# A change to a kernel

A Trainium2 kernel in raw Bass. Each change is traced through the code before it is run; then its result is given, and at the end why.

## The inputs

The reference program's inputs, by name, type and shape:

~~~text
L0_attn_hidden_states: float32 [16, 256, 128]
L0_attn_Wq: float32 [128, 128]
L0_attn_bq: float32 [128]
L0_attn_Wk: float32 [128, 128]
L0_attn_bk: float32 [128]
L0_attn_Wv: float32 [128, 128]
L0_attn_bv: float32 [128]
L0_attn_Wfq: float32 [128, 128]
L0_attn_bfq: float32 [128]
L0_attn_Wfk: float32 [128, 128]
L0_attn_bfk: float32 [128]
L0_ffn_norm_scale: float32 [128]
L0_ffn_gate_w: float32 [32, 128]
L0_ffn_gate_b: float32 [32]
L0_ffn_w1: float32 [32, 256, 128]
L0_ffn_b1: float32 [32, 256]
L0_ffn_w2: float32 [32, 128, 128]
L0_ffn_b2: float32 [32, 128]
~~~

## The kernel

This version passes the check below. Parts that the changes do not touch are left out, as marked.

~~~python
from contextlib import ExitStack
import concourse.bass as bass
from concourse import mybir
P = 128
H = 128
NTOK = 4096
NTILE = NTOK // P
NCHUNK = 2
CT = NTILE // NCHUNK
NE = 32
TOPK = 4
PAIRS = CT * TOPK
GT = 4
EW = 3 * H
ST = -(-(CT * TOPK + NE - 1) // (2 * GT)) * 2 * GT
NG = ST // GT
GW = GT * H
SLOTS = ST * P
NB = CT // 2
NHEAD = 16
HD = H // NHEAD
EPS = 1e-5
LIMIT = 7.0
NPHASE = 2 * NCHUNK
NRG = CT // GT
CG = 4
NCG = CT // CG
KVW = H + NHEAD
NGF = NCHUNK * NG
SCALAR_TILES = [t for t in range(CT) if t % GT < GT // 2]
VECTOR_TILES = [t for t in range(CT) if t % GT >= GT // 2]
COMB_A = NG + 4
CTA = 10
COMB_B = 2
CTB = 4
STORE_LAG = 5
NIDLE = 18
ALU = mybir.AluOpType
ACT = mybir.ActivationFunctionType
F32 = mybir.dt.float32
BF16 = mybir.dt.bfloat16
I32 = mybir.dt.int32
U32 = mybir.dt.uint32
X_AXIS = mybir.AxisListType.X
def sweep(eng, lead, n, tail, body, cut=None, late=None, steps=2):
    for k in range(lead):
        body(k, k % 2, k // 2)
    for first, stop, run in ((lead, cut or n, body), (cut or n, n, late)):
        if first < stop:
            assert (stop - first) % steps == 0 and first % 2 == 0
            with eng.Fori(0, (stop - first) // steps) as i:
                for j in range(steps):
                    run(i * steps + (first + j), j % 2, i * (steps // 2) + (first + j) // 2)
    for k in range(n, n + tail):
        (late or body)(k, k % 2, k // 2)
def live(k, lag, n):
    return not isinstance(k, int) or 0 <= k - lag < n
def wait_count(eng, sem, count):
    if not isinstance(count, int) or count > 0:
        eng.wait_ge(sem, count)
def build(nc, x, wq, bq, wk, bk, wvT, bv, wfqT, bfq, wfkT, bfk,
          nscale, gwT, gate_b, w12T, b1, b2, out, xs, ys):
    with ExitStack() as ctx:
        def sb(name, shape, dt=F32):
            return ctx.enter_context(nc.sbuf_tensor(name, shape, dt))
        def sem(name):
            return ctx.enter_context(nc.semaphore(name))
        X = sb("X", [P, NTILE * H])
        U = sb("U", [P, NTILE * H])
        W = sb("W", [P, NE * EW])
        YG = sb("YG", [P, PAIRS, H])
        xrow = sb("xrow", [P, 2, GW])
        xT = sb("xT", [P, 2, GW])
        glulin = sb("glulin", [P, 2, 2, GW])
        glu, lin = glulin[:, 0], glulin[:, 1]
        swish = sb("swish", [P, 2, GW])
        hid = sb("hid", [P, 2, GW])
        hidT = sb("hidT", [P, 2, GW])
        yrow = sb("yrow", [P, 2, GW])
        ident = sb("ident", [P, P])
        centre = sb("centre", [P, P])
        overH = sb("overH", [3, P], BF16)
        before = sb("before", [P, P], BF16)
# ... lines 84 to 156 left out
        PS = ctx.enter_context(nc.psum_tensor("PS", [P, 8, 512], F32))
        TP = [PS[:, 0, :], PS[:, 1, :]]
        H1 = [PS[:, 2:4, :].rearrange("p a n -> p (a n)"), PS[:, 4:6, :].rearrange("p a n -> p (a n)")]
        HT = PS[:, 6, :]
        YP = PS[:, 7, :]
        LOG = [PS[:, 2, 0:GT * NE], PS[:, 5, 0:GT * NE]]
        RANK = PS[:, 3, :]
        CNT = PS[0:NE, 4, 0:1]
        SPAN = PS[0:NE, 4, 2:3]
        BASE = PS[:, 4, 4:4 + NE]
        EID = PS[0:1, 4, 64:64 + ST]
        EXPERT = PS[:, 7, 384:384 + NE]
        WTOP = [PS[:, 5, 256 + c * PAIRS:256 + (c + 1) * PAIRS] for c in range(NCHUNK)]
        KV = PS[:, 6, 0:H + 2]
        CTX = PS[:, 7, 0:2 * KVW].rearrange("p (a n) -> p a n", a=2)
# ... lines 172 to 191 left out
        base_done = sem("base_done")
        weighted = sem("weighted")
        b2_turned = sem("b2_turned")
        b2_copied = sem("b2_copied")
        b2_done = sem("b2_done")
        b2_added = sem("b2_added")
        uT_done = sem("uT_done")
        tT_done = sem("tT_done")
        logits_done = sem("logits_done")
        top_done = sem("top_done")
        topi_done = sem("topi_done")
        dlog_ready = sem("dlog_ready")
        elog_ready = sem("elog_ready")
        mask_ready = sem("mask_ready")
        tsum_ready = sem("tsum_ready")
        counted = sem("counted")
        ntiles_ready = sem("ntiles_ready")
        spans_done = sem("spans_done")
        ended_ready = sem("ended_ready")
        eid_done = sem("eid_done")
        rows_ready = sem("rows_ready")
        route_done = sem("route_done")
        scattered = [sem(f"scattered{c}") for c in range(NCHUNK)]
        xrow_loaded = [sem(f"xrow_loaded{r}") for r in range(2)]
        turned = sem("turned")
        xT_ready = sem("xT_ready")
        multiplied = sem("multiplied")
        glu_ready = sem("glu_ready")
        lin_ready = sem("lin_ready")
        swish_ready = sem("swish_ready")
        hid_ready = sem("hid_ready")
        hidT_ready = sem("hidT_ready")
        yrow_ready = sem("yrow_ready")
        yrow_stored = [sem(f"yrow_stored{r}") for r in range(2)]
        gathered = [sem(f"gathered{r}") for r in range(2)]
        combined = sem("combined")
        fold_done = sem("fold_done")
        fold_copied = sem("fold_copied")
        bias_ready = sem("bias_ready")
        centre_ready = sem("centre_ready")
        shift_done = sem("shift_done")
        w_ready = sem("w_ready")
        b1_spread = sem("b1_spread")
        arow_ready = sem("arow_ready")
        aT_ready = sem("aT_ready")
        qkv_turned = sem("qkv_turned")
        nmax_ready = sem("nmax_ready")
        esm_ready = sem("esm_ready")
        v_copied = sem("v_copied")
        qT_ready = sem("qT_ready")
# ... lines 242 to 250 left out
        out_v = out.rearrange("(g t p) h -> g p t h", t=CG, p=P)
        xs_v = [a.rearrange("(g p q) h -> g p (q h)", p=P, q=GT) for a in xs]
        ys_v = [a.rearrange("(g p q) h -> g p (q h)", p=P, q=GT) for a in ys]
        ZN = 8 * H
        zero = YG[:, 0:8, :].rearrange("p (o a) h -> p o (a h)", o=1)
        ZW = PAIRS // 2 * H
        NZ = SLOTS * H // (P * ZW)
        assert NZ * P * ZW == SLOTS * H
        NROUTER, NB12, NATTN, NW = 3, 3 + TOPK, 7 + 3, 1
        NCONST = 20
        def w1_pair(k):
            return W[:, bass.ds(k * (2 * EW), 2 * EW)].rearrange("p (e n) -> p e n", n=EW)[:, :, 0:2 * H]
        block = ctx.enter_context(nc.Block())
        @block.sync
        def _(sp):
            for g in range(NRG):
                t = slice(g * GT, (g + 1) * GT)
                sp.dma_start(X[:, g * GW:(g + 1) * GW].rearrange("p (t h) -> p t h", h=H), x_v[0][:, t])\
                    .then_inc(x_loaded[g], 16)
            sp.dma_start(scale_col[:], nscale).then_inc(router_loaded, 16)
            sp.dma_start(gw[:], gwT).then_inc(router_loaded, 16)
            sp.dma_start(gb_f[:], gate_b.partition_broadcast(96)).then_inc(router_loaded, 16)
            for r in range(3):
                sp.dma_start(b1_f[NE * r:NE * r + NE, :], b1).then_inc(b_loaded, 16)
            for k in range(TOPK):
                sp.dma_start(b2_s[NE * k:NE * k + NE, :], b2).then_inc(b_loaded, 16)
            sp.wait_ge(zero_ready, 1)
            for c in range(NCHUNK):
                for z in range(NZ):
                    sp.dma_start(xs[c].rearrange("(z p a) h -> z p (a h)", z=NZ, p=P)[z]
                                 .rearrange("p (o n) -> p o n", n=ZN), zero.broadcast_to([P, ZW // ZN, ZN]))\
                        .then_inc(filled[c], 16)
                if c == 0:
                    for d in range(1, NCHUNK):
                        sp.dma_start(X[:, d * CT * H:(d + 1) * CT * H].rearrange("p (t h) -> p t h", h=H),
                                     x_v[d]).then_inc(x_rest_loaded, 16)
                    sp.dma_start(W[:], w12T).then_inc(w_loaded, 16)
                    for dst, src in ((wq_s, wq), (wk_s, wk), (wfq_s, wfqT), (wfk_s, wfkT)):
                        sp.dma_start(dst[:], src).then_inc(attn_loaded, 16)
                    sp.dma_start(qkvW[:, 2 * H:3 * H], wvT).then_inc(attn_loaded, 16)
                    sp.dma_start(bqk_s[:, 0:1], bq).then_inc(attn_loaded, 16)
                    sp.dma_start(bqk_s[:, 1:2], bk).then_inc(attn_loaded, 16)
                    for n, src in enumerate((bfq, bfk, bv)):
                        sp.dma_start(abias_f[:, n * H:(n + 1) * H], src.partition_broadcast(96)).then_inc(attn_loaded, 16)
            sp.wait_ge(bias_ready, 2)
            for q in range(3):
                sp.dma_start(b1_3[q:q + 1, :].rearrange("o (e n) -> o e n", n=2 * H), b1_p[NE * q:NE * q + NE, :])\
                    .then_inc(b1_spread, 16)
            def experts(f):
                def load(c, k, r):
                    t0 = f * (NGF + 3) + c * NG
                    wait_count(sp, turned, k + (t0 - 4 if c == 0 and isinstance(k, int) and k < 2 else t0 - 1))
                    sp.dma_start(xrow[:, r, :], xs_v[c][bass.ds(k, 1)].rearrange("g p n -> (g p) n"))\
                        .then_inc(xrow_loaded[r], 16)
                def store(c, k, r):
                    sp.wait_ge(yrow_ready, k + (f * NGF + c * NG + 1))
                    sp.dma_start(ys_v[c][bass.ds(k, 1)].rearrange("g p n -> (g p) n"), yrow[:, r, :])\
                        .then_inc(yrow_stored[r], 16)
                lead = STORE_LAG + 1
                for c in range(NCHUNK):
                    sp.wait_ge(scattered[c], 16 * PAIRS * (f + 1))
                    for k in range(lead):
                        load(c, k, k % 2)
                        if k >= STORE_LAG:
                            store(c, k - STORE_LAG, (k - STORE_LAG) % 2)
                        elif c:
                            store(c - 1, NG - STORE_LAG + k, (NG - STORE_LAG + k) % 2)
                    with sp.Fori(0, (NG - lead) // 2) as i:
                        for r in range(2):
                            load(c, i * 2 + (lead + r), r)
                            store(c, i * 2 + (lead + r - STORE_LAG), (r + STORE_LAG) % 2)
                for k in range(NG - STORE_LAG, NG):
                    store(NCHUNK - 1, k, k % 2)
            for f in range(2):
                experts(f)
            for c in range(NCHUNK):
                for g in range(NCG):
                    sp.wait_ge(b2_added, NCHUNK + c + 1)
                    done = PAIRS * (NCHUNK + c) + CG * TOPK * (g + 1)
                    sp.wait_ge(combined, done - TOPK if done == PAIRS * NPHASE else done)
                    t = c * CT + g * CG
                    n = CG - 1 if t + CG == NTILE else CG
                    sp.dma_start(out_v[c * NCG + g][:, 0:n], X[:, t * H:(t + n) * H].rearrange("p (t h) -> p t h", h=H))\
                        .then_inc(out_stored, 16)
            sp.wait_ge(combined, PAIRS * NPHASE)
            sp.dma_start(out_v[NTILE // CG - 1][:, CG - 1], X[:, (NTILE - 1) * H:NTILE * H]).then_inc(out_stored, 16)
            sp.wait_ge(out_stored, 16 * (NCHUNK * NCG + 1))
        @block.gpsimd
        def _(pool):
            made = [0]
            def step(ins):
                made[0] += 1
                ins.then_inc(const_step, 1)
# ... lines 344 to 396 left out
            def keep_to_experts(f, c, i):
                k, part = divmod((36 * i + (2750 if c else -50)) // 10, 10)
                if k < 1:
                    return
                if part >= 7 and k < NGF:
                    pool.wait_ge(xT_ready, f * NGF + k + 1)
                elif part >= 5 and k >= 3:
                    pool.wait_ge(hidT_ready, f * NGF + k - 2)
                elif part >= 2:
                    pool.wait_ge(turned, f * (NGF + 3) + k + 1)
                elif k > 1:
                    pool.wait_ge(multiplied, f * (NGF + 2) + k - 1)
            def keep_to_front(i):
                if 20 <= i < 32 and (i - 20) % 3 == 0:
# ... lines 411 to 438 left out
            def keep_to_b2(i):
                if i == 16:
                    pool.wait_ge(b2_copied, 4 * NCHUNK)
                elif i == 20 or i == 24:
                    pool.wait_ge(b2_done, NCHUNK + (i - 16) // 4)
            def scatter(ph):
                c = ph % NCHUNK
                pool.wait_ge(u_done, CT // 2 * (ph + 1))
                pool.wait_ge(u2_done, CT // 2 * (ph + 1))
                pool.wait_ge(rows_ready, CT * ph + (GT if ph else 1))
                if ph < NCHUNK:
                    pool.wait_ge(filled[c], 16 * NZ)
# ... lines 451 to 467 left out
            def gather(ph):
                c = ph % NCHUNK
                for r in range(2):
                    pool.wait_ge(yrow_stored[r], 16 * (NG // 2) * (ph + 1))
                if ph == 0:
                    for d in range(NCHUNK):
                        pool.wait_ge(filled[d], 16 * NZ)
                for t in range(CT):
# ... lines 476 to 478 left out
                    for k in range(TOPK):
                        if c == 0:
                            keep_to_experts(ph // NCHUNK, 1, t * TOPK + k)
                        elif ph == 1:
                            keep_to_attention(0, t * TOPK + k)
                        else:
                            keep_to_b2(t * TOPK + k)
                        i = c * PAIRS + t * TOPK + k
                        pool.indirect_dma_start(
                            out=YG[:, t * TOPK + k, :], out_offset=None,
                            in_=ys[c], in_offset=bass.IndirectOffsetOnAxis(ap=row[:, i:i + 1], axis=0),
                        ).then_inc(gathered[t % 2], 16)
            for f in range(2):
# ... lines 492 to 496 left out
        def _(act):
            a = nc.scalar
            def normalise(n):
                act.wait_ge(var_ready, n + 1)
                a.activation(vq[:], vq[:], ACT.Sqrt).then_inc(std_ready, 1)
            def route(ph, n):
# ... lines 503 to 505 left out
                if ph >= NCHUNK:
                    act.wait_ge(scattered[c], 16 * PAIRS * (ph // NCHUNK))
                def rows(first, stop):
                    for t in SCALAR_TILES[first:stop]:
                        i = (c * CT + t) * H
                        a.activation(U[:, i:i + H], X[:, i:i + H], ACT.Identity, scale=rs[:, CT + t:CT + t + 1],
                                     bias=nshift[:, t:t + 1]).then_inc(u_done, 1)
                rows(0, GT)
                if ph == 0:
                    act.wait_ge(router_loaded, 16 * NROUTER)
                for q in range(NRG):
                    Q = ph * NRG + q
                    act.wait_ge(uT_done, Q + 1)
                    wait_count(act, logits_done, Q - 1)
                    a.activation(tT[:, q % 2, :], TP[q % 2], ACT.Copy, scale=scale_col[:, 0:1]).then_inc(tT_done, 1)
                    if q == 0:
                        rows(GT, CT // 2)
                act.wait_ge(res_ready, ph + 1)
                for t in range(CT):
                    xt = X[:, (c * CT + t) * H:(c * CT + t + 1) * H]
                    if t in SCALAR_TILES:
                        act.wait_ge(u_done, CT // 2 * ph + SCALAR_TILES.index(t) + 1)
                    else:
                        act.wait_ge(u2_done, CT // 2 * ph + VECTOR_TILES.index(t) + 1)
                    a.activation(xt, xt, ACT.Identity, scale=bscale[:, t:t + 1], bias=bshift[:, t:t + 1])\
                        .then_inc(base_done, 1)
                act.wait_ge(dlog_ready, ph + 1)
                a.activation(elog[:], dlog[:], ACT.Exp).then_inc(elog_ready, 1)
            def experts(f):
                g0, t0, m0 = f * NGF, f * (NGF + 3), f * (NGF + 2)
                def step(k, r, m):
                    s = 1 - r
                    if live(k, 4, NGF):
                        act.wait_ge(multiplied, k + (m0 - 1))
                        wait_count(act, yrow_stored[r], (m + (g0 // 2 - 2)) * 16)
                        a.activation(yrow[:, r, :], YP, ACT.Copy).then_inc(yrow_ready, 1)
                    if live(k, 2, NGF):
                        act.wait_ge(glu_ready, k + (g0 - 1))
                        wait_count(act, hid_ready, k + (g0 - 3))
                        a.activation(swish[:, r, :], glu[:, r, :], ACT.Gelu_apprx_sigmoid).then_inc(swish_ready, 1)
                    if live(k, 3, NGF):
                        act.wait_ge(turned, k + (t0 + 1))
                        wait_count(act, multiplied, k + (m0 - 2))
                        a.activation(hidT[:, s, :], HT, ACT.Copy).then_inc(hidT_ready, 1)
                    if live(k, 0, NGF):
                        act.wait_ge(turned, k + (t0 + 1))
                        wait_count(act, multiplied, k + (m0 - 1))
                        a.activation(xT[:, r, :], TP[r], ACT.Copy, bias=1.0).then_inc(xT_ready, 1)
                sweep(act, 8, NGF, 4, step, steps=4)
            def attention(c, n):
                n0, a0, b0 = c * NB, c * (NB + 2), c * (NB + 1)
                normalise(n)
                act.wait_ge(norm_ready, n + 1)
                def norm_rows(k, s):
                    wait_count(act, qkv_turned, k + (a0 - 1))
                    for i in range(2):
                        t = k * 2 + i
                        a.activation(arow[:, s, i * H:(i + 1) * H], X[:, bass.ds((t + c * CT) * H, H)], ACT.Identity,
                                     scale=rs[:, bass.ds(t, 1)], bias=nshift[:, bass.ds(t, 1)]).then_inc(arow_ready, 1)
                def step(k, r, m):
                    s = 1 - r
                    if live(k, -1, NB):
                        norm_rows(k + 1, s)
                    if live(k, 0, NB):
                        act.wait_ge(qkv_turned, k + (a0 + 1))
                        a.activation(aT[:, r, :], PS[:, 0, 0:2 * H], ACT.Copy).then_inc(aT_ready, 1)
                    if live(k, 2, NB):
                        act.wait_ge(qkv_turned, k + (a0 + 1))
                        wait_count(act, ctx_kv_done, k + (b0 - 2))
                        a.activation(qT[:, r, :], PS[:, 1, 0:2 * H], ACT.Copy).then_inc(qT_ready, 1)
                    if live(k, 1, NB):
                        act.wait_ge(nmax_ready, k + n0)
                        wait_count(act, ctx_kv_done, k + (b0 - 2))
                        for i in range(4):
                            a.activation(esm[:, s, i, :], PS[:, 2 + 2 * s + i // 2, (i % 2) * H:(i % 2 + 1) * H], ACT.Exp,
                                         bias=nmax[:, s, i:i + 1], accum_out=ssum[:, s, i:i + 1]).then_inc(esm_ready, 1)
                    if c == 0 and live(k, 1, NB):
                        act.wait_ge(srec_ready, k + n0)
                        for i in range(2):
                            a.activation(vext[:, s, i, 0:H], PS[:, 2 + 2 * s + i, 2 * H:3 * H], ACT.Copy,
                                         scale=vext[:, s, i, H:H + 1]).then_inc(v_copied, 1)
# ... lines 587 to 590 left out
            def shifted_w1(k, r, m):
                act.wait_ge(shift_done, k + 1)
                a.activation(w1_pair(k), TP[r].rearrange("p (e n) -> p e n", e=2), ACT.Copy).then_inc(w_ready, 1)
            sweep(act, 0, NE // 2, 0, shifted_w1)
            def add_b2(f):
                for c in range(NCHUNK):
                    act.wait_ge(b2_turned, f * NCHUNK + c + 1)
                    for i in range(2):
                        a.activation(weightsT[c][i], PS[:, 2 * i:2 * i + 2, :].rearrange("p b n -> p (b n)"), ACT.Copy)\
                            .then_inc(b2_copied, 1)
# ... lines 601 to 608 left out
        def _(dve):
            v = nc.vector
            linked = [0]
            def link(ins):
                linked[0] += 1
                ins.then_inc(chain, 1)
                dve.wait_ge(chain, linked[0])
            def stats(t, c):
                v.bn_stats(st[:, bass.ds(t * 6, 6)], X[:, bass.ds(t * H, H)]).then_inc(stats_done[c], 1)
            def normalise(c, done, n, rows):
                dve.wait_ge(stats_done[c], CT * done)
                s6 = st[:, c * CT * 6:(c + 1) * CT * 6].rearrange("p (t s) -> p s t", s=6)
# ... lines 621 to 633 left out
            def route(ph, n, between=None):
# ... lines 635 to 652 left out
                for q in range(NRG):
                    Q = ph * NRG + q
# ... lines 655 to 699 left out
                def begins(first, stop):
                    link(v.tensor_tensor(RANK[:, first * NE:stop * NE].rearrange("p (t e) -> p t e", e=NE),
                                         RANK[:, first * NE:stop * NE].rearrange("p (t e) -> p t e", e=NE),
                                         base[:].rearrange("p (o e) -> p o e", o=1)
                                         .broadcast_to([P, stop - first, NE]), ALU.add))
                def slots(first, stop):
                    n = stop - first
                    pr = slice(first * TOPK, stop * TOPK)
                    ch = chosen[:, (c * CT + first) * TOPK * NE:(c * CT + stop) * TOPK * NE]
                    pl = place[:, first * TOPK * NE:stop * TOPK * NE]
                    link(v.tensor_tensor(pl.rearrange("p (t k e) -> p t k e", k=TOPK, e=NE),
                                         ch.rearrange("p (t k e) -> p t k e", k=TOPK, e=NE),
                                         RANK[:, first * NE:stop * NE].rearrange("p (t o e) -> p t o e", o=1, e=NE)
                                         .broadcast_to([P, n, TOPK, NE]), ALU.mult))
                    with nc.allow_low_precision(reason="one integer and zeros"):
                        link(v.tensor_reduce(pos[:, pr], pl.rearrange("p (t e) -> p t e", e=NE), X_AXIS, ALU.add))
                def slots_to_rows(first, stop):
                    pr = slice(first * TOPK, stop * TOPK)
                    linked[0] += 1
                    v.tensor_scalar(pos_a[:, pr], pos[:, pr], P - 1, None, ALU.bitwise_and).then_inc(chain, 1)
                    link(v.tensor_scalar(pos_b[:, pr], pos[:, pr], 7, GT - 1, ALU.logical_shift_right, ALU.bitwise_and))
                    link(v.scalar_tensor_tensor(pos_a[:, pr], pos_a[:, pr], float(GT - 1), pos[:, pr], ALU.mult, ALU.add))
                    v.scalar_tensor_tensor(row[:, c * PAIRS + first * TOPK:c * PAIRS + stop * TOPK], pos_b[:, pr],
                                           float(1 - P), pos_a[:, pr], ALU.mult, ALU.add).then_inc(rows_ready, stop - first)
                def tile_experts():
                    dve.wait_ge(eid_done, ph + 1)
                    v.tensor_scalar(eid[:, c * ST:(c + 1) * ST], EID, float(NE - 1), float(EW), ALU.min, ALU.mult)\
                        .then_inc(route_done, 1)
                def end():
                    v.tensor_scalar(ended[:], slot_no[:], span[:, 0:1], None, ALU.is_ge).then_inc(ended_ready, 1)
                def rows(first, stop):
                    slots(first, stop)
                    slots_to_rows(first, stop)
                if c == NCHUNK - 1:
                    end()
                    begins(0, CT)
                    tile_experts()
                    rows(0, GT)
                elif ph == 0:
                    begins(0, 1)
                    rows(0, 1)
                    begins(1, CT)
                    rows(1, GT)
                    end()
                    tile_experts()
                else:
                    begins(0, GT)
                    rows(0, GT)
                    end()
                    begins(GT, CT)
                    tile_experts()
                def weights():
                    dve.wait_ge(elog_ready, ph + 1)
                    el = elog[:].rearrange("p (t k) -> p t k", k=TOPK)
                    link(v.tensor_reduce(esum[:], el, X_AXIS, ALU.add))
                    link(v.reciprocal(erec[:], esum[:]))
                    link(v.scalar_tensor_tensor(wtop[:, c * PAIRS:(c + 1) * PAIRS].rearrange("p (t k) -> p t k", k=TOPK),
                                                el, 0.5, erec[:].rearrange("p (t o) -> p t o", o=1).broadcast_to(tk),
                                                ALU.mult, ALU.mult))
                return slots, slots_to_rows, weights
            def split(src, rest, dst):
                link(v.tensor_copy(dst[:], src[:]))
                link(v.tensor_tensor(rest[:], src[:], dst[:], ALU.subtract))
                for q in (1, 2):
                    link(v.tensor_copy(dst[NE * q:NE * q + NE, :], rest[NE * q:NE * q + NE, :]))
                link(v.tensor_tensor(rest[64:96, :], rest[64:96, :], dst[64:96, :], ALU.subtract))
                v.tensor_copy(dst[64:96, :], rest[64:96, :]).then_inc(bias_ready, 1)
            class Combine:
                def __init__(self, t, r, m, c, f):
                    self.t, self.r, self.m, self.c, self.f, self.ph = t, r, m, c, f, f * NCHUNK + c
                def add(self, j):
                    t, base = self.t, PAIRS * self.ph
                    if j == 0:
                        dve.wait_ge(gathered[self.r], (self.m + (self.ph * CT // 2 + 1)) * (16 * TOPK))
                    else:
                        dve.wait_ge(combined, t * TOPK + (base + j))
                    xt = X[:, bass.ds(t * H + self.c * CT * H, H)]
                    v.scalar_tensor_tensor(xt, YG[:, bass.ds(t * TOPK + j, 1), :].rearrange("p o h -> p (o h)"),
                                           wtop[:, bass.ds(t * TOPK + (self.c * PAIRS + j), 1)], xt,
                                           ALU.mult, ALU.add).then_inc(combined, 1)
                def stats(self):
                    dve.wait_ge(combined, self.t * TOPK + (PAIRS * self.ph + TOPK))
                    stats(self.t + self.c * CT, self.c)
            def experts(f):
                g0, t0, m0 = f * NGF, f * (NGF + 3), f * (NGF + 2)
                def step(k, r, adding=None):
                    s = 1 - r
                    h1 = H1[s].rearrange("p (q g f) -> p g q f", q=GT, g=2)
                    def add(j):
                        if adding:
                            adding.add(j)
                    add(0)
                    if live(k, 1, NGF):
                        dve.wait_ge(multiplied, k + m0)
                        wait_count(dve, swish_ready, k + (g0 - 2))
                        v.tensor_scalar(glu[:, s, :].rearrange("p (q f) -> p q f", q=GT), h1[:, 0],
                                        LIMIT, None, ALU.min).then_inc(glu_ready, 1)
                    add(1)
                    if live(k, 1, NGF):
                        wait_count(dve, hid_ready, k + (g0 - 2))
                        v.tensor_scalar(lin[:, s, :].rearrange("p (q f) -> p q f", q=GT), h1[:, 1],
                                        -LIMIT, LIMIT, ALU.max, ALU.min).then_inc(lin_ready, 1)
                    add(2)
                    if live(k, 1, NGF):
                        dve.wait_ge(swish_ready, k + g0)
                        dve.wait_ge(lin_ready, k + g0)
                        if live(k, 3, NGF):
                            dve.wait_ge(turned, k + (t0 + 1))
                        v.scalar_tensor_tensor(hid[:, s, :], lin[:, s, :], 1.0, swish[:, s, :], ALU.add, ALU.mult)\
                            .then_inc(hid_ready, 1)
                    add(3)
                    if adding and f == 0:
                        adding.stats()
                if f == 0:
                    dve.wait_ge(b2_added, NCHUNK)
                dve.wait_ge(base_done, CT * (f * NCHUNK + 1))
                for k in range(4):
                    step(k, k % 2)
                with dve.Fori(0, (COMB_A - 4) // 4) as i:
                    for j in range(4):
                        step(i * 4 + (4 + j), j % 2)
                with dve.Fori(0, CTA // 2) as i:
                    for j in range(4):
                        step(i * 4 + (COMB_A + j), j % 2, Combine(i * 2 + j // 2, j // 2, i, 0, f) if j % 2 else None)
                for k in range(COMB_A + 2 * CTA, NGF + 1):
                    step(k, k % 2)
            def combine(ph, first, stop):
                c = ph % NCHUNK
                bank = 6 if c else 0
                if ph != NCHUNK:
                    dve.wait_ge(b2_added, ph // NCHUNK * NCHUNK + NCHUNK)
                pairs = [(t0, t0 + 1) for t0 in range(first, stop, 2)]
                if ph == NPHASE - 1:
                    pairs[-1:] = [(stop - 2,), (stop - 1,)]
                for tiles in pairs:
                    t0, n = tiles[0], len(tiles)
                    for t in tiles:
                        dve.wait_ge(gathered[t % 2], 16 * TOPK * ((ph * CT + t) // 2 + 1))
                    if t0 > first:
                        dve.wait_ge(combined, PAIRS * ph + TOPK * (t0 - 2))
                    for k in range(TOPK):
                        for t in tiles:
                            if k:
                                dve.wait_ge(combined, PAIRS * ph + TOPK * t0 + n * (k - 1) + t - t0 + 1)
                            xt = X[:, (c * CT + t) * H:(c * CT + t + 1) * H]
                            part = PS[:, bank, t % GT * H:(t % GT + 1) * H]
                            w = c * PAIRS + t * TOPK + k
                            v.scalar_tensor_tensor(part if k < TOPK - 1 else xt, YG[:, t * TOPK + k, :], wtop[:, w:w + 1],
                                                   part if k else xt, ALU.mult, ALU.add).then_inc(combined, 1)
                    if ph < NCHUNK:
                        for t in (t0, t0 + 1):
                            dve.wait_ge(combined, PAIRS * ph + TOPK * (t0 + 2) - 2 + t % 2 + 1)
                            stats(c * CT + t, c)
            def attention(c, n):
                n0, a0, b0 = c * NB, c * (NB + 2), c * (NB + 1)
                normalise(c, 2, n, slice(0, CT))
                def step(k, r):
                    s = 1 - r
                    t = (k - COMB_B) // 2
                    adding = c == 0 and r == 0 and 0 <= t < CTB
                    tile = Combine(t, t % 2, t // 2, NCHUNK - 1, 0)
                    def add(j):
                        if adding:
                            tile.add(j)
                    if live(k, 1, NB):
                        dve.wait_ge(qkv_turned, k + (a0 + 1))
                        v.tensor_reduce(nmax[:, s, :].rearrange("p (a b) -> p a b", a=2),
                                        PS[:, 2 + 2 * s:4 + 2 * s, 0:2 * H].rearrange("p a (b h) -> p a b h", b=2),
                                        X_AXIS, ALU.max, negate=True).then_inc(nmax_ready, 1)
                    add(0)
                    if live(k, 3, NB):
                        dve.wait_ge(ctx_kv_done, k + (b0 - 1))
                        v.reciprocal(drec[:], CTX[:, :, H:KVW]).then_inc(drec_ready, 1)
                        add(1)
                        dve.wait_ge(drec_ready, k + (n0 - 2))
                        v.tensor_tensor(CTX[:, :, 0:H].rearrange("p a (h d) -> p a h d", d=HD),
                                        CTX[:, :, 0:H].rearrange("p a (h d) -> p a h d", d=HD),
                                        drec[:].rearrange("p a (h o) -> p a h o", o=1).broadcast_to([P, 2, NHEAD, HD]),
                                        ALU.mult).then_inc(ctxs_ready, 1)
                        add(2)
                        dve.wait_ge(ctxs_ready, k + (n0 - 2))
                        xt = X[:, bass.ds((k - 3) * (2 * H) + c * CT * H, 2 * H)]
                        xt = xt.rearrange("p (a n) -> p a n", a=2)
                        v.tensor_tensor(xt, xt, CTX[:, :, 0:H], ALU.add).then_inc(attn_done, 1)
                    else:
                        add(1)
                        add(2)
                    if live(k, 1, NB):
                        dve.wait_ge(esm_ready, (k + n0) * 4)
                        wait_count(dve, ctx_kv_done, k + (b0 - 2))
                        v.reciprocal(vext[:, s, :, H:H + 1],
                                     ssum[:, s, :].rearrange("p (a b) -> p a b", b=2)[:, :, 1:2]).then_inc(srec_ready, 1)
                        if c:
                            dve.wait_ge(srec_ready, k + n0)
                            v.tensor_tensor(vext[:, s, :, 0:H], PS[:, 2 + 2 * s:4 + 2 * s, 2 * H:3 * H],
                                            vext[:, s, :, H:H + 1].broadcast_to([P, 2, H]), ALU.mult)\
                                .then_inc(v_copied, 2)
                    if live(k, 2, NB):
                        dve.wait_ge(ctx_kv_done, k + (b0 - 1))
                        v.tensor_tensor(kvd[:, r, 0:H], KV[:, 0:H], headblock[:], ALU.mult).then_inc(kvd_ready, 1)
                        v.tensor_tensor(kvd[:, r, H:KVW], headcol[:], KV[:, H:H + 1].broadcast_to([P, NHEAD]),
                                        ALU.mult).then_inc(kvd_ready, 1)
                    add(3)
                    if live(k, 3, NB):
                        dve.wait_ge(attn_done, k + (n0 - 2))
                        for i in range(2):
                            stats((k - 3) * 2 + (i + c * CT), c)
                    if adding:
                        tile.stats()
# ... lines 909 to 916 left out
            for c in range(NCHUNK):
# ... lines 918 to 927 left out
                if c == 0:
                    dve.wait_ge(b_loaded, 16 * NB12)
                    split(b1_f, b1_r, b1_p)
                    link(v.tensor_tensor(centre[:], centre[:], ident[:], ALU.add))
                    v.tensor_scalar(centre[:], centre[:], scale_col[:, 0:1], None, ALU.mult).then_inc(centre_ready, 1)
            dve.wait_ge(fold_done, 1)
            dve.wait_ge(attn_loaded, 16 * NATTN)
# ... lines 935 to 975 left out
        def _(pe):
            te = nc.tensor
            def turn(dst, src, n):
                for q in range(n):
                    last = te.transpose(dst[:, q * P:(q + 1) * P], src[:, q * H:(q + 1) * H], ident[:])
                return last
            def route(ph):
                c = ph % NCHUNK
                def turned(q):
                    pe.wait_ge(u_done, CT // 2 * ph + (q + 1) * (GT // 2))
                    pe.wait_ge(u2_done, CT // 2 * ph + (q + 1) * (GT // 2))
                    wait_count(pe, tT_done, ph * NRG + q - 1)
                    t0 = (c * CT + q * GT) * H
                    turn(TP[q % 2], U[:, t0:t0 + GW], GT).then_inc(uT_done, 1)
                def scores(q):
                    pe.wait_ge(tT_done, ph * NRG + q + 1)
                    wait_count(pe, topi_done, (ph * NRG + q - 1) * GT)
                    for i in range(GT):
                        te.matmul(LOG[q % 2][:, i * NE:(i + 1) * NE], tT[:, q % 2, i * P:(i + 1) * P], gw[:],
                                  start=(i == 0), stop=False)
                    if ph == q == 0:
                        pe.wait_ge(bias_ready, 1)
                    te.matmul(LOG[q % 2].rearrange("p (t e) -> p t e", e=NE), parts_on[:],
                              gb_p[:].rearrange("p (o e) -> p o e", o=1).broadcast_to([96, GT, NE]), start=False, stop=True)\
                        .then_inc(logits_done, 1)
                def rank(q):
# ... lines 1002 to 1006 left out
                    if q == NRG - 1:
                        for i in range(GT):
                            last = te.matmul(CNT, own[i], ones[:, 0:1], start=False, stop=(i == GT - 1))
                        last.then_inc(counted, 1)
                    te.matmul(RANK[:, first:stop], before[:], mask[:, first:stop], start=(q == 0), stop=False)
                    for i in range(GT - 1):
                        n = GT - 1 - i
                        te.matmul(RANK[:, first + (i + 1) * NE:stop].rearrange("p (t e) -> p t e", e=NE), ones[:],
                                  own[i].rearrange("p (o e) -> p o e", o=1).broadcast_to([P, n, NE]),
                                  start=False, stop=(q == NRG - 1 and n == 1))
                    if q < NRG - 1:
                        pe.wait_ge(tsum_ready, ph * (NRG - 1) + q + 1)
                        ts = tsum[:, q * NE:(q + 1) * NE]
                        te.matmul(CNT, ts, ones[:, 0:1], start=(q == 0), stop=False)
                        te.matmul(RANK[:, stop:end].rearrange("p (t e) -> p t e", e=NE), ones[:],
                                  ts.rearrange("p (o e) -> p o e", o=1).broadcast_to([P, (end - stop) // NE, NE]),
                                  start=False, stop=False)
                turned(0)
                for q in range(NRG):
                    if q + 1 < NRG:
                        turned(q + 1)
                    scores(q)
                    if q >= 2:
                        rank(q - 2)
                rank(NRG - 2)
                rank(NRG - 1)
                pe.wait_ge(ntiles_ready, ph + 1)
                te.matmul(SPAN, ends[:], ntiles[:], start=True, stop=True)
                te.matmul(BASE, ntiles[:, 0:1].broadcast_to([NE, P]), starts128[:], start=True, stop=True)\
                    .then_inc(spans_done, 1)
                pe.wait_ge(ended_ready, ph + 1)
                pe.wait_ge(based, 2 * ph + 2)
                te.matmul(EID, ones[0:NE, 0:1], ended[:], start=True, stop=True).then_inc(eid_done, 1)
            def experts(f):
                g0 = f * NGF
                def experts_of(g):
                    _, es = nc.values_load_multi_w_load_instructions(
                        eid[0:1, bass.ds(g * GT, GT)], engines=[te.engine], min_val=0, max_val=(NE - 1) * EW,
                        skip_runtime_bounds_check_because="the router cuts them to NE - 1 times EW")
                    return es
                def step(k, r, m):
                    s = 1 - r
                    if live(k, 0, NGF):
                        pe.wait_ge(xrow_loaded[r], (m + (g0 // 2 + 1)) * 16)
                        wait_count(pe, xT_ready, k + (g0 - 1))
                        last = turn(TP[r], xrow[:, r, :], GT)
                        if not live(k, 3, NGF):
                            last.then_inc(turned, 1)
                    if live(k, 3, NGF):
                        pe.wait_ge(hid_ready, k + (g0 - 2))
                        wait_count(pe, hidT_ready, k + (g0 - 3))
                        turn(HT, hid[:, s, :], GT).then_inc(turned, 1)
                    if live(k, 1, NGF):
                        es = experts_of(k - 1)
                        pe.wait_ge(xT_ready, k + g0)
                        wait_count(pe, glu_ready, k + (g0 - 2))
                        wait_count(pe, lin_ready, k + (g0 - 2))
                        for q in range(GT):
                            h1 = H1[s][:, q * 2 * H:(q + 1) * 2 * H]
                            last = te.matmul(h1, xT[:, s, q * P:(q + 1) * P], W[:, bass.ds(es[q], 2 * H)],
                                             start=True, stop=True)
                        if not live(k, 3, NGF):
                            last.then_inc(multiplied, 1)
                    if live(k, 3, NGF):
                        es = experts_of(k - 3)
                        pe.wait_ge(hidT_ready, k + (g0 - 2))
                        wait_count(pe, yrow_ready, k + (g0 - 3))
                        for q in range(GT):
                            y = YP[:, q * H:(q + 1) * H]
                            last = te.matmul(y, hidT[:, s, q * P:(q + 1) * P], W[:, bass.ds(es[q] + 2 * H, H)],
                                             start=True, stop=True)
                        last.then_inc(multiplied, 1)
                sweep(pe, 8, NGF, 3, step, steps=8)
            def attention(c):
                n0 = c * NB
                def step(k, r, m):
                    s = 1 - r
                    if live(k, 1, NB):
                        pe.wait_ge(aT_ready, k + n0)
                        wait_count(pe, v_copied, (k + (n0 - 2)) * 2)
                        for i in range(2):
                            o = PS[:, 2 + 2 * s + i, 0:3 * H]
                            te.matmul(o, parts_on[:], abias_p[:], start=True, stop=False)
                            te.matmul(o, aT[:, s, i * P:(i + 1) * P], qkvW[:], start=False, stop=True)
                    if live(k, 0, NB):
                        pe.wait_ge(arow_ready, (k + (n0 + 1)) * 2)
                        wait_count(pe, aT_ready, k + n0)
                        last = turn(PS[:, 0, :], arow[:, r, :], 2)
                        if not live(k, 2, NB):
                            last.then_inc(qkv_turned, 1)
                    if live(k, 2, NB):
                        pe.wait_ge(esm_ready, (k + (n0 - 1)) * 4)
                        wait_count(pe, qT_ready, k + (n0 - 2))
                        for i in range(2):
                            last = te.transpose(PS[:, 1, i * P:(i + 1) * P], esm[:, r, 2 * i, :], ident[:])
                        last.then_inc(qkv_turned, 1)
                    if live(k, 3, NB):
                        pe.wait_ge(kvd_ready, (k + (n0 - 2)) * 2)
                        pe.wait_ge(qT_ready, k + (n0 - 2))
                        wait_count(pe, attn_done, k + (n0 - 3))
                        for i in range(2):
                            last = te.matmul(CTX[:, i, :], qT[:, s, i * P:(i + 1) * P], kvd[:, s, :],
                                             start=True, stop=True)
                        if not live(k, 2, NB):
                            last.then_inc(ctx_kv_done, 1)
                    if live(k, 2, NB):
                        pe.wait_ge(v_copied, (k + (n0 - 1)) * 2)
                        wait_count(pe, kvd_ready, (k + (n0 - 2)) * 2)
                        for i in range(2):
                            last = te.matmul(KV, esm[:, r, 2 * i + 1, :], vext[:, r, i, :], start=(i == 0), stop=(i == 1))
                        last.then_inc(ctx_kv_done, 1)
                sweep(pe, 4, NB, 3, step, steps=4)
            pe.wait_ge(const_step, NCONST)
            for i in range(NIDLE):
                te.matmul(TP[0], ones[:], ones[:, 0:1].broadcast_to([P, GW]), start=True, stop=True)
            pe.wait_ge(router_loaded, 16 * NROUTER)
            for c in range(NCHUNK):
# ... lines 1124 to 1127 left out
            for n, wf in enumerate((wfq_s, wfk_s)):
                last = te.matmul(PS[0:96, 7, n * H:(n + 1) * H], bqk_s[:, n:n + 1].broadcast_to([P, 96]), wf[:],
                                 start=True, stop=True)
            last.then_inc(fold_done, 1)
            def add_b2(f):
                for c in range(NCHUNK):
# ... lines 1134 to 1136 left out
                    for b in range(NRG):
                        last = turn(PS[:, b, :], place[:, b * GW:(b + 1) * GW], GT)
                    last.then_inc(b2_turned, 1)
                for c in range(NCHUNK):
                    for i in range(2):
                        pe.wait_ge(b2_copied, 2 * (f * NCHUNK + c) + i + 1)
                        for t in range(CT // 2):
                            last = te.matmul(PS[:, (0 if c else 4) + 2 * i + t // GT, t % GT * H:(t % GT + 1) * H],
                                             weightsT[c][i][:, t * P:(t + 1) * P], b2_s[:], start=True, stop=True)
                    last.then_inc(b2_done, 1)
            pe.wait_ge(w_loaded, 16 * NW)
            pe.wait_ge(b1_spread, 16 * 3)
            pe.wait_ge(centre_ready, 1)
            def shift(k, r, m):
                wait_count(pe, w_ready, k - 1)
                o = TP[r].rearrange("p (e n) -> p e n", e=2)
                te.matmul(o, centre[:], w1_pair(k), start=True, stop=False)
                te.matmul(o, overH[:], b1_3[:, bass.ds(k * (4 * H), 4 * H)].rearrange("p (e n) -> p e n", e=2),
                          start=False, stop=True)\
                    .then_inc(shift_done, 1)
# ... lines 1157 to 1162 left out
            for f in range(2):
# ... lines 1164 to 1167 left out
                experts(f)
                pe.wait_ge(yrow_ready, (f + 1) * NGF)
                if f == 0:
                    pe.wait_ge(bias_ready, 3)
# ... lines 1172 to 1177 left out
def kernel(L0_attn_hidden_states, L0_attn_Wq, L0_attn_bq, L0_attn_Wk, L0_attn_bk, L0_attn_Wv, L0_attn_bv,
# ... lines 1179 to 1201 left out
    for name, a in laid:
        a = np.ascontiguousarray(a)
        arrays["in_" + name] = a
        args.append(nc.dram_tensor("in_" + name, a.shape, mybir.dt.from_np(a.dtype), kind="ExternalInput").ap())
    out = nc.dram_tensor("out", (NTOK, H), F32, kind="ExternalOutput").ap()
    xs = [nc.dram_tensor(f"xs{c}", (SLOTS, H), F32, kind="Internal").ap() for c in range(NCHUNK)]
    ys = [nc.dram_tensor(f"ys{c}", (SLOTS, H), F32, kind="Internal").ap() for c in range(NCHUNK)]
# ... lines 1209 to 1212 left out
~~~

## The check

Each version is built for the chip and then run in the instruction-level simulator with its race detector on. The run must end, and the outputs must be finite and agree with the reference within bounds. A version can fail by a data race, a semaphore race, a deadlock, NaN or inf, wrong values, a read of memory that it has not written, or a refusal by the build. The simulator fills memory that was never written with NaN and refuses most reads of bytes that still belong to an earlier tile.

## Change 1, to the kernel above

~~~diff
--- before.py
+++ after.py
@@ -35,6 +35,7 @@
 CTB = 4
 STORE_LAG = 5
 NIDLE = 18
+SQ = 32
 ALU = mybir.AluOpType
 ACT = mybir.ActivationFunctionType
 F32 = mybir.dt.float32
@@ -213,7 +214,9 @@
         route_done = sem("route_done")
         scattered = [sem(f"scattered{c}") for c in range(NCHUNK)]
         xrow_loaded = [sem(f"xrow_loaded{r}") for r in range(2)]
+        blocks_loaded = [sem(f"blocks_loaded{r}") for r in range(2)]
         turned = sem("turned")
+        blocks_turned = sem("blocks_turned")
         xT_ready = sem("xT_ready")
         multiplied = sem("multiplied")
         glu_ready = sem("glu_ready")
@@ -300,8 +303,13 @@
                 def load(c, k, r):
                     t0 = f * (NGF + 3) + c * NG
                     wait_count(sp, turned, k + (t0 - 4 if c == 0 and isinstance(k, int) and k < 2 else t0 - 1))
-                    sp.dma_start(xrow[:, r, :], xs_v[c][bass.ds(k, 1)].rearrange("g p n -> (g p) n"))\
-                        .then_inc(xrow_loaded[r], 16)
+                    rows = xs_v[c][bass.ds(k, 1)].rearrange("g p n -> (g p) n")
+                    sp.dma_start(xrow[:, r, 0:GW - H], rows[:, 0:GW - H]).then_inc(xrow_loaded[r], 16)
+                    wait_count(sp, blocks_turned, k + (f * NGF + c * NG - 1))
+                    for j in range(P // SQ):
+                        sp.dma_start(xrow[j * SQ:(j + 1) * SQ, r, GW - H:GW].rearrange("a (i b) -> a i b", b=SQ),
+                                     rows[:, GW - H + j * SQ:GW - H + (j + 1) * SQ].rearrange("(i a) b -> a i b", a=SQ))\
+                            .then_inc(blocks_loaded[r], 16)
                 def store(c, k, r):
                     sp.wait_ge(yrow_ready, k + (f * NGF + c * NG + 1))
                     sp.dma_start(ys_v[c][bass.ds(k, 1)].rearrange("g p n -> (g p) n"), yrow[:, r, :])\
@@ -549,6 +557,7 @@
                         a.activation(hidT[:, s, :], HT, ACT.Copy).then_inc(hidT_ready, 1)
                     if live(k, 0, NGF):
                         act.wait_ge(turned, k + (t0 + 1))
+                        act.wait_ge(blocks_turned, k + (g0 + 1))
                         wait_count(act, multiplied, k + (m0 - 1))
                         a.activation(xT[:, r, :], TP[r], ACT.Copy, bias=1.0).then_inc(xT_ready, 1)
                 sweep(act, 8, NGF, 4, step, steps=4)
@@ -782,18 +791,26 @@
                     stats(self.t + self.c * CT, self.c)
             def experts(f):
                 g0, t0, m0 = f * NGF, f * (NGF + 3), f * (NGF + 2)
-                def step(k, r, adding=None):
+                def step(k, r, m, adding=None):
                     s = 1 - r
                     h1 = H1[s].rearrange("p (q g f) -> p g q f", q=GT, g=2)
                     def add(j):
                         if adding:
                             adding.add(j)
+                    def turn_blocks(n, b, m):
+                        dve.wait_ge(blocks_loaded[b], (m + (g0 // 2 + 1)) * (16 * P // SQ))
+                        wait_count(dve, xT_ready, n + (g0 - 1))
+                        v.transpose(TP[b][:, GW - H:GW], xrow[:, b, GW - H:GW]).then_inc(blocks_turned, 1)
                     add(0)
+                    if isinstance(k, int) and k == 0:
+                        turn_blocks(0, 0, 0)
                     if live(k, 1, NGF):
                         dve.wait_ge(multiplied, k + m0)
                         wait_count(dve, swish_ready, k + (g0 - 2))
                         v.tensor_scalar(glu[:, s, :].rearrange("p (q f) -> p q f", q=GT), h1[:, 0],
                                         LIMIT, None, ALU.min).then_inc(glu_ready, 1)
+                    if live(k, -1, NGF):
+                        turn_blocks(k + 1, s, m + r)
                     add(1)
                     if live(k, 1, NGF):
                         wait_count(dve, hid_ready, k + (g0 - 2))
@@ -814,15 +831,19 @@
                     dve.wait_ge(b2_added, NCHUNK)
                 dve.wait_ge(base_done, CT * (f * NCHUNK + 1))
                 for k in range(4):
-                    step(k, k % 2)
+                    step(k, k % 2, k // 2)
                 with dve.Fori(0, (COMB_A - 4) // 4) as i:
                     for j in range(4):
-                        step(i * 4 + (4 + j), j % 2)
-                with dve.Fori(0, CTA // 2) as i:
+                        step(i * 4 + (4 + j), j % 2, i * 2 + (4 + j) // 2)
+                def four(i):
                     for j in range(4):
-                        step(i * 4 + (COMB_A + j), j % 2, Combine(i * 2 + j // 2, j // 2, i, 0, f) if j % 2 else None)
+                        step(i * 4 + (COMB_A + j), j % 2, i * 2 + (COMB_A + j) // 2,
+                             Combine(i * 2 + j // 2, j // 2, i, 0, f) if j % 2 else None)
+                with dve.Fori(0, CTA // 2 - 1) as i:
+                    four(i)
+                four(CTA // 2 - 1)
                 for k in range(COMB_A + 2 * CTA, NGF + 1):
-                    step(k, k % 2)
+                    step(k, k % 2, k // 2)
             def combine(ph, first, stop):
                 c = ph % NCHUNK
                 bank = 6 if c else 0
@@ -1049,7 +1070,7 @@
                     if live(k, 0, NGF):
                         pe.wait_ge(xrow_loaded[r], (m + (g0 // 2 + 1)) * 16)
                         wait_count(pe, xT_ready, k + (g0 - 1))
-                        last = turn(TP[r], xrow[:, r, :], GT)
+                        last = turn(TP[r], xrow[:, r, :], GT - 1)
                         if not live(k, 3, NGF):
                             last.then_inc(turned, 1)
                     if live(k, 3, NGF):
~~~

### Trace

1. The diff, hunk by hunk.
- `SQ = 32` is a new constant.
- Semaphores `blocks_loaded[0..1]` and `blocks_turned` are added.
- SP `load`: one DMA of `xrow[:, r, :]` becomes a DMA of columns 0:384 plus four DMAs into columns 384:512, gated by `blocks_turned`.
- ACT experts: a wait on `blocks_turned` is added before the copy `TP[r]` -> `xT[:, r, :]`.
- DVE experts: `step` takes `m`. `turn_blocks` writes `TP[b][:, 384:512]` (PSUM bank b) from `xrow[:, b, 384:512]`.
- DVE loops: the last trip of the second `Fori` is peeled as `four(4)`.
- PE experts: `turn(TP[r], xrow[:, r, :], GT - 1)` now writes bank r, columns 0:384 only.

2. Constants. CT=16, PAIRS=64, ST = ceil(95/8)*8 = 96, NG=24, NGF=48, GW=512, GW-H=384, COMB_A=28, CTA=10. The new name P // SQ is 4.

3. Do the layouts give a true transpose? DMA j puts `rows[i*32+a, 384+j*32+b]` at partition j*32+a, column 384+i*32+b. Both sides have shape [32, 4, 32] with contiguous runs of 32 floats, and the destination takes its partitions from dim 0. The DVE transposes each 32x32 block in place (the Trainium skill's VectorE page gives 32x32 blocks only). Partition j*32+b, column 384+i*32+a of TP then holds `rows[i*32+a, 384+j*32+b]`. That is the full transpose, so the values are right.

4. Is the operand legal? The source is fp32 SBUF [128,128] and the output is fp32 PSUM, a 4-byte write, which VectorE may make. The skill's transpose table lists SBUF as that path's destination and does not say PSUM is refused. A small doubt about the build stays open here.

5. Counts on `blocks_loaded`. Each load adds 4*16 = 64 to parity r. The wait is `(m + (g0 // 2 + 1)) * (16 * P // SQ)`, and 16*128//32 = 64.
- n=0: m=0, needs 64.
- n=1, from k=0: m+r = 0, s=1, needs 64 on parity 1.
- n=2, from k=1: m+r = 1, b=0, needs 128.
- n=47, from k=46: m=23, b=1, needs 24*64.
- f=1, n=0: g0//2=24, needs 25*64, the 25th load of parity 0.
All agree. Can two loads of one parity be in flight at once? Global load K waits `blocks_turned` >= K-1, so group K-2 has been turned and its 64 had all arrived. That also protects the overwritten bytes of `xrow`, and the unchanged `turned` wait covers columns 0:384 against PE.

6. Loop ends. The first `Fori` has 6 trips, k=4..27. The second now has 4 trips, k=28..43. `four(4)` gives k=44..47 as integers, where `live(47, -1, 48)` tests 48 < 48 and is false. Then k=48. Hence turn_blocks runs for n=0..47 exactly once per f, 48 increments. `Combine` gets integers 8 and 9 for t and 4 for i, as the former last trip would have computed.

7. Could it deadlock? ACT at step k needs `blocks_turned` >= k+1, done in DVE step k-1. DVE step k-1 asks `multiplied` >= k-1 and then `xT_ready` >= k-1, which follow from PE and ACT steps up to k-1. The risky spot is DVE step 29, whose `add(0)` waits for `gathered` of tile 0. By then turn_blocks(29) is done. SP stores chunk 0's group 23 after global load 28, which needs `blocks_turned` >= 27. Pool's printed `keep_to_experts` for i=0..3 asks for `hidT_ready` 25, `xT_ready` 28, `turned` 29 and `hidT_ready` 26, all met by PE and ACT steps through 28. For t=1 at DVE step 31, i=7 asks `multiplied` >= 29. No cycle appears.

8. Now the bank. PE and DVE both write `TP[r]`, bank r, on all 128 partitions. Does a wait keep them apart for group n? PE:
`pe.wait_ge(xrow_loaded[r], ...)`, `wait_count(pe, xT_ready, k + (g0 - 1))`, then three transposes into columns 0:384.
DVE:
`dve.wait_ge(blocks_loaded[b], ...)`, `wait_count(dve, xT_ready, n + (g0 - 1))`, then `v.transpose(TP[b][:, GW - H:GW], ...)`.
PE never waits on `blocks_turned`, and `turn_blocks` never waits on `turned`. The bytes are disjoint, yet the skill's PSUM page says that a TensorE write and a VectorE write on one bank x quadrant at the same time collide even at disjoint columns, and must be guarded by bank.

9. Might a neighbouring wait order them indirectly? Take n=10 at f=0. DVE step 9 first waits `multiplied` >= 9, which PE gives at the end of its step 9. PE's next instructions are step 10's turn of TP[0], needing `xT_ready` >= 9, already met for its step 9 matmul. The DVE, released by the same increment, runs the 512-wide `glu` op and then turn_blocks(10, 0), also with `xT_ready` >= 9. Both start from the same point and neither is behind the other. The DVE's `multiplied` wait covers only PE step 9, before the turn in question. In the reverse direction, PE step 10's turn waits on nothing that the DVE does after step 9's turn_blocks. `hid_ready` comes after the turn in PE's step.

10. Could SP provide the order through the data? `xrow_loaded` and `blocks_loaded` come from separate DMAs, which the skill says are not ordered by their queue. Even with columns 0:384 first, that completion releases PE without telling the DVE whether PE has finished. Load n=12 waits both `turned` and `blocks_turned`, so it orders only the next use of the slot. ACT's two waits join PE and DVE after both writes. The pair stays unordered for group 10, and likewise for group 0, whose turn_blocks has no `multiplied` wait at all.

11. Was the printed code careful of this elsewhere? H1 alternates between banks 2-3 and 4-5 under `glu_ready` and `lin_ready`. The EID matmul in bank 4 waits on `based`. HT and YP are gated by `hidT_ready` and `yrow_ready`. Only the new pair lacks a guard.

12. Earlier users of banks 0 and 1. At f=0 turn_blocks(0) has `xT_ready` at count -1, hence no wait. The `shift` matmuls write TP and ACT reads it under `w_ready`. Whether `b2_added` follows them depends on lines left out (add_b2 and the calls), so nothing is rested on it.

13. Weighing. Layout, counts, slot reuse and progress hold. The fault is the unordered PE and DVE writes in one PSUM bank and the same quadrants, recurring in nearly every group, with a common release that brings them close in time. The build's view of a DVE transpose into PSUM is a lesser risk. The forecast is a race report for a PSUM bank conflict on TP during the first experts pass.

Verdict before the run: it fails with a data race (chance of passing: 10 in 100).

### Result

The version failed with a data race.

~~~text
PsumBankConflict: PSUM bank conflict (core 0): DVE WRITE(PS) and the earlier PE WRITE(PS) both use PSUM bank 0, partitions 0-31, and nothing orders them: the earlier instruction is PE instruction #251 and engine DVE is only synchronized with PE instructions through #248.
Prior Instruction I-6372 :  PE Matmult out=[dt.float32@PS_set+256:[[4096, 128], [1, 128]]] in=[dt.float32@ident_set:[[128, 128], [1, 128]], dt.float32@xrow_set+256:[[1024, 128], [1, 128]]] start_tensor_calc=True stop_tensor_calc=True is_transpose=True tile_size=(128, 128) tile_position=(0, 0)  update:S[turned]++1
Current Instruction I-4099 : DVE StreamTranspose wait:S[blocks_loaded0]>=64 out=[dt.float32@PS_set+384:[[4096, 128], [1, 128]]] in=[dt.float32@xrow_set+384:[[1024, 128], [1, 128]]]  update:S[blocks_turned]++1
~~~

## Trying a fix

Steps 8 to 10 found this fault. PE #251, updating `turned`, is group 0's third transpose; the DVE transpose, after `blocks_loaded0` >= 64, knows PE only through #248. `turn_blocks` must wait for its own group's `turned` count, so DVE follows PE in bank 0.

~~~diff
--- before.py
+++ after.py
@@ -801,4 +801,5 @@
                         dve.wait_ge(blocks_loaded[b], (m + (g0 // 2 + 1)) * (16 * P // SQ))
                         wait_count(dve, xT_ready, n + (g0 - 1))
+                        dve.wait_ge(turned, n + (t0 + 1))
                         v.transpose(TP[b][:, GW - H:GW], xrow[:, b, GW - H:GW]).then_inc(blocks_turned, 1)
                     add(0)
~~~

Count t0 + n + 1 follows group n's PE turn in both passes; the later turn of that bank waits for `xT_ready`, which follows `blocks_turned`. From n = 3 the count comes with the `HT` turn, which needs `hid_ready` n - 2, given in DVE step n - 2, before `turn_blocks(n)` in step n - 1. So no cycle appears. The remaining risk is a second fault in the values or the left-out lines. Chance of passing: 85 in 100.

The patched version passed the check.

The pass confirms that the added wait on `turned` removes the reported conflict, in the simulator only, since the patched version was not run on a chip. It cures the fault. It gives up the overlap of the block transpose with PE's three transposes of its group and, from group 3 on, with the `HT` turn that carries the increment. PE's turn already waits for the same `xT_ready` count, so `turn_blocks`' own such wait became redundant.

## Why change 1 failed

The rule is the skill's PSUM page's: guard by bank x quadrant, even for disjoint columns. Before the change PE alone wrote `TP[r]` in this loop, ACT's copy waited for `turned`, and PE's next turn there waited for `xT_ready`. Overlapping TensorE and VectorE writes raised `PSUM_COLLISION` (disjoint columns on one host only), and a colliding VectorE write is mostly dropped: on a chip, results can be wrong when the two coincide.

The trace in hindsight. The verdict was right, and steps 8 to 10 decided it. Step 10 named group 0, the very pair reported, and step 12 gave its `xT_ready` count of -1, which emits no wait. Step 4's doubt about a DVE transpose into PSUM is settled for the build and the simulator, since StreamTranspose was emitted and the patched version passed. Step 12 left a question on omitted lines; the patched version's pass shows no conflict there in the simulator.

To carry over. When two of TensorE, ScalarE and VectorE access one PSUM bank and quadrant, for reads or for writes, check that a chain of waits orders the two accesses: neither disjoint columns nor a consumer that waits for both writers does that. A wait that counts only earlier groups, as the wait of `turn_blocks` on `xT_ready` does, does not order two writes of the same group, and for the first group it may emit no wait at all.
